# A change to a kernel

A Trainium2 kernel in raw Bass. Each change is traced through the code before it is run; then its result is given, and at the end why.

## The inputs

From the reference program:

~~~python
kernel_name = 'mk_conv_seq_d4_conv_nchw256_r4_854a8d'
~~~

The reference program's inputs, by name, type and shape:

~~~text
x: float32 [8, 64, 32, 32]
L0_conv_ln1_scale: float32 [64]
L0_conv_ln1_bias: float32 [64]
L0_conv_w_qkv: float32 [64, 192]
L0_conv_b_qkv: float32 [192]
L0_conv_w_proj: float32 [64, 64]
L0_conv_b_proj: float32 [64]
L0_conv_rel_bias_table: float32 [225, 8]
L0_conv_ln2_scale: float32 [64]
L0_conv_ln2_bias: float32 [64]
L0_conv_w_mlp1: float32 [64, 256]
L0_conv_b_mlp1: float32 [256]
L0_conv_w_mlp2: float32 [256, 64]
L0_conv_b_mlp2: float32 [64]
L1_conv_bias: float32 [64]
L1_conv_up_filter: float32 [12, 12]
L1_conv_down_filter: float32 [12, 12]
L2_conv_W_in: float32 [8, 32]
L2_conv_W_x: float32 [16, 33]
L2_conv_W_dt: float32 [1, 16]
L2_conv_b_dt: float32 [16]
L2_conv_A_logs: float32 [16, 16]
L2_conv_Ds: float32 [16]
L2_conv_W_out: float32 [16, 8]
L2_conv_gn_w: float32 [64]
L2_conv_gn_b: float32 [64]
L3_conv_ln_w: float32 [64]
L3_conv_ln_b: float32 [64]
L3_conv_skip_scale: float32 [1]
L3_conv_proj_w: float32 [64, 64]
L3_conv_proj_b: float32 [64]
L3_conv_in_w: float32 [64, 16]
L3_conv_conv_w: float32 [32, 1, 4]
L3_conv_conv_b: float32 [32]
L3_conv_xproj_w: float32 [36, 32]
L3_conv_dt_w: float32 [32, 4]
L3_conv_dt_b: float32 [32]
L3_conv_A_log: float32 [32, 16]
L3_conv_Dp: float32 [32]
L3_conv_out_w: float32 [16, 32]
L3_conv_fc1_w: float32 [256, 64]
L3_conv_fc1_b: float32 [256]
L3_conv_fc2_w: float32 [64, 256]
L3_conv_fc2_b: float32 [64]
~~~

## The kernel

This version passes the check below. Parts that the changes do not touch are left out, as marked.

~~~python
from contextlib import ExitStack
import numpy as np
import concourse.bass as bass
from concourse import mybir
F32 = mybir.dt.float32
F32R = mybir.dt.float32r
ALU = mybir.AluOpType
ACT = mybir.ActivationFunctionType
AX = mybir.AxisListType
ds = bass.ds
B, C, H, W = 8, 64, 32, 32
P = 128
# ... lines 13 to 49 left out
def wait(eng, sem, value):
    if isinstance(value, int) and value <= 0:
        return
    eng.wait_ge(sem, value)
def live(p, n):
    return not isinstance(p, int) or 0 <= p < n
# ... lines 56 to 183 left out
class Scope:
    def __init__(self, nc, ctx):
        self.nc, self.ctx = nc, ctx
    def sb(self, name, shape, dt=F32):
        return self.ctx.enter_context(self.nc.sbuf_tensor(name, shape, dt))
    def banks(self, name, n, shape=(P, N), dt=F32):
        return [self.ctx.enter_context(self.nc.psum_tensor(f"{name}{k}", list(shape), dt)) for k in range(n)]
    def sem(self, name):
        return self.nc.alloc_semaphore(name=name)
def reserve(nc, ctx, groups, tag=""):
    m = Scope(nc, ctx)
    found, tiles = {}, {}
    for group in groups:
        at, width = layout(CONST[group])
        t, loaded = m.sb(f"k_{group}{tag}", [P, width]), m.sem(f"k_{group}{tag}_in")
# ... lines 199 to 209 left out
def layernorm(nc, consts, tag, src, dst, scale_name, bias_name, arrived=None, shared=None):
    with ExitStack() as ctx:
# ... lines 212 to 216 left out
        centered, squared, var_done, logged, rstd_done, norm_done, out_done = (
            m.sem(tag + x) for x in ("centered", "squared", "var", "logged", "rstd", "norm", "out"))
# ... lines 219 to 251 left out
        def _(dve):
            dve.wait_ge(const_in, 16)
            for n in range(CHUNKS):
                dve.wait_ge(rstd_done, n + 1)
                dve.wait_ge(squared, n + 1)
                dve.tensor_tensor(normed[:, n % 2], center[n % DEEP][:], rstd[:, n % DEEP],
                                  ALU.mult).then_inc(norm_done, 1)
                dve.wait_ge(norm_done, n + 1)
                dve.tensor_scalar(dst[:, n * N:(n + 1) * N], normed[:, n % 2], c[scale_name], c[bias_name],
                                  ALU.mult, ALU.add).then_inc(out_done, 1)
# ... lines 262 to 266 left out
def attention(nc, consts, rel, rel_in, xn, x):
    with ExitStack() as ctx:
# ... lines 269 to 284 left out
        bias_done, zeroed, bq_done = (m.sem("a_" + x) for x in ("bias", "zeroed", "bq"))
        win_done, qk_done, v_done, q_out, k_out, v_out, y_done, x_done, mix_done = (
            m.sem("a_" + x) for x in ("win", "qk", "v", "qout", "kout", "vout", "y", "x", "mix"))
        keys_done, s_done, added, top_done, shifted, exp_done, inv_done, scaled_done, t_done, t_out, o_done = (
            m.sem("a_" + x) for x in ("keys", "s", "added", "top", "shifted", "exp", "inv", "scaled", "t", "tout", "o"))
        R = WROW
        LAG_Q, LAG_V, LAG_K, LAG_S, LAG_E, LAG_T, LAG_TO, LAG_O, LAG_N, LAG_M, LAG_Y = 1, 3, 3, 4, 5, 6, 6, 7, 9, 10, 11
# ... lines 292 to 413 left out
        def _(dve):
            dve.wait_ge(const_in, 16)
            dve.tensor_scalar(bq_scaled[:], c["bq"], float(HD) ** -0.5, None, ALU.mult).then_inc(bq_done, 1)
# ... lines 417 to 419 left out
            def body(s, u):
                p = s - LAG_V
                if u % R == LAG_V and live(p, PAIRS):
# ... lines 423 to 427 left out
                    for k2 in range(2):
                        dve.tensor_tensor(vals[:, par, :, 2 * k2:2 * k2 + 2],
                                          v[:, :, None, 32 * k2:32 * k2 + 32].to_broadcast([P, R * HALVES, 2, 32]),
                                          mask[:, None].to_broadcast([P, R * HALVES, 2, 32]),
                                          ALU.mult).then_inc(v_out, R // 2)
                p = s - LAG_S
                if live(p, PAIRS):
# ... lines 435 to 438 left out
                    dve.tensor_tensor(logit[:, b].rearrange("p a b -> p (a b)"), ps_s[b][:],
                                      bias[:].rearrange("p a b -> p (a b)"), ALU.add).then_inc(added, 1)
# ... lines 441 to 443 left out
                if (u - LAG_N) % R == R - 1 and live(p, PAIRS):
# ... lines 445 to 450 left out
                    dve.tensor_tensor(scaled[:], ps_o[par][:, 0:ROWCOLS], inv[:], ALU.mult).then_inc(scaled_done, R)
                p = s - LAG_Y
                if (u - LAG_Y) % R == R - 1 and live(p, PAIRS):
# ... lines 454 to 456 left out
                    dve.scalar_tensor_tensor(out=x[:, cols], in0=ps_o[par][:, 0:ROWCOLS], scalar=c["bp"], in1=x[:, cols],
                                             op0=ALU.add, op1=ALU.add).then_inc(x_done, R)
            skewed(dve, PAIRS, UN, PEEL, body)
        @block.gpsimd
        def _(pool):
            pool.memset(qs[:], 0.0).then_inc(zeroed, 1)
            pool.wait_ge(const_in, 16)
            def body(s, u):
                p = s - LAG_K
                if live(p, PAIRS):
# ... lines 467 to 469 left out
                    pool.tensor_tensor(keys[:, b],
                                       ks[:, par, None, w * WIN:(w + 1) * WIN].to_broadcast([P, HEADS, WIN]),
                                       c["kmask"][:, :, None].to_broadcast([P, HEADS, WIN]),
                                       ALU.mult).then_inc(keys_done, 1)
# ... lines 474 to 480 left out
def antialiased(nc, consts, x, xt, selr, ysel):
    with ExitStack() as ctx:
# ... lines 483 to 492 left out
        band_hi, band_lo, tp_done, pos_hi, tp_out, act_hi = (
            m.sem("f_" + t) for t in ("bandhi", "bandlo", "tp", "poshi", "tpout", "acthi"))
        up_done, lin_done, rect_done, clamped, act_done, acc_done, tile_done, back_done, x_done, tok_done, xt_done, split_done = (
            m.sem("f_" + t) for t in ("up", "lin", "rect", "clamped", "act", "acc", "tile", "back", "x", "tok", "xt", "split"))
        copied = m.sem("f_copied")
# ... lines 498 to 502 left out
        def _(pe):
# ... lines 504 to 530 left out
            def back(t):
# ... lines 532 to 546 left out
            for j in range(UPB + LAG + 2):
# ... lines 548 to 552 left out
                if rest == 0 and 0 <= t < TILES:
                    back(t)
# ... lines 555 to 593 left out
        def _(dve):
# ... lines 595 to 607 left out
            for j in range(UPB):
                dve.wait_ge(lin_done, j + 1)
                dve.scalar_tensor_tensor(out=rect[:, j % 2], in0=lin[:, j % 2], scalar=SLOPE, in1=lin[:, j % 2],
                                         op0=ALU.mult, op1=ALU.max).then_inc(rect_done, 1)
# ... lines 612 to 630 left out
            for t in range((UPB - 1 - KM - LAG - 2) // BLK + 1, TILES):
                put(t)
        @block.gpsimd
        def _(pool):
            for way in range(2):
                pool.wait_ge(band_hi, way + 1)
                pool.tensor_tensor(band_parts[:, way, 1], bands[way], band_parts[:, way, 0].bitcast(F32),
                                   ALU.subtract).then_inc(band_lo, 1)
STEPS = 64
UNROLL, PEEL = 8, 8
def prepare_a(m, tag, c, blocks_of_a):
    low, grown, neg = (m.sb(tag + t, [P, blocks_of_a]) for t in ("alow", "agrown", "aneg"))
    low_done, grown_done, neg_done = (m.sem(tag + t) for t in ("alowd", "agrownd", "anegd"))
    def on_vector(dve):
        dve.tensor_scalar(low[:], c["alog"], AMAX, None, ALU.min).then_inc(low_done, 1)
        dve.wait_ge(grown_done, 1)
        dve.tensor_scalar(neg[:], grown[:], -1.0, None, ALU.mult).then_inc(neg_done, 1)
    def on_scalar(act):
        act.wait_ge(low_done, 1)
        act.activation(grown[:], low[:], ACT.Exp).then_inc(grown_done, 1)
        act.wait_ge(neg_done, 1)
    return neg, on_vector, on_scalar
UNITS = 128
UNROLL2, PEEL2 = 16, 16
def skewed2(eng, body):
    for s in range(PEEL2):
        body(s, s)
    with eng.Fori(0, (UNITS - PEEL2) // UNROLL2) as r:
        for u in range(UNROLL2):
            body(r * UNROLL2 + (PEEL2 + u), u)
    for s in range(UNITS, UNITS + PEEL2):
        body(s, s % UNROLL2)
def scan2(nc, consts, x, xt, y, selr, ysel):
    with ExitStack() as ctx:
        m = Scope(nc, ctx)
        c, const_in = consts["l2"]
        NPX, PX = 2 * N // TOK, N // TOK
        wdt, bdt2, wskip = m.sb("s_wdtb", [P, P]), m.sb("s_bdt2", [P, 1]), m.sb("s_wskip", [P, HALVES, P])
        xp = m.sb("s_xp", [P, N])
        delta, du = m.sb("s_delta", [P, N]), m.sb("s_du", [P, N])
        ex, one, ln = (m.sb("s_" + t, [P, N]) for t in ("ex", "one", "ln"))
        negid = m.sb("s_negid", [P, P], F32R)
        parts_b, parts_c, parts_d, parts_u = (m.sb("s_parts" + t, [P, 2, 2, N], F32R) for t in "bcdu")
        fore, aft = m.sb("s_fore", [P, 2, NPX, TOK]), m.sb("s_aft", [P, 2, NPX, TOK])
        ahead, back = (m.sb("s_" + t, [P, 4, 2 * N]) for t in ("ahead", "back"))
        prod = m.sb("s_prod", [P, 2, 2 * N])
        bs, cs = m.sb("s_bs", [P, 2, 2, N]), m.sb("s_cs", [P, 4, 2, N])
        ps_d, ps_u = m.banks("s_pd", 1, (P, 2 * N))[0], m.banks("s_pu", 2, (P, 2 * N))
        ps_m, ps_y = (m.banks("s_p" + t, 1)[0] for t in "my")
        ready, zeroed = (m.sem("s_" + t) for t in ("ready", "zeroed"))
        xp_ps, xp_done, dt_ps, b_ps, c_ps, away_done, relu_done, ex_done, one_done, ln_done, grown_done, off_done, \
            log_done, delta_done, du_done, b_rest, c_rest = (m.sem("s_" + t) for t in (
                "xpps", "xpd", "dtps", "bps", "cps", "awayd", "relud", "exd", "oned", "lnd", "grownd", "offd",
                "logd", "deltad", "dud", "brest", "crest"))
        hi_d, hi_u, hi_b, hi_c, lo_d, lo_u, lo_b, lo_c = (
            m.sem("s_" + t) for t in ("hid", "hiu", "hib", "hic", "lod", "lou", "lob", "loc"))
        d_ps, fore_done, aft_done, u_rep, fed, ahead_done, back_done, prod_done, b_rep, b_copied, c_rep, \
            c_copied, y_part, y_done = (m.sem("s_" + t) for t in (
                "dps", "fored", "aftd", "urep", "fed", "aheadd", "backd", "prodd", "brepd", "bcop",
                "crepd", "ccop", "ypart", "ydone"))
# ... lines 691 to 702 stand in the diff
            def spread(banks, sels, images, parts):
                for part in range(2):
                    for bank, sel, image in zip(banks, sels, images):
                        rows = slice(image // 4 * 64, image // 4 * 64 + 64)
                        mm = pe.matmul(bank, selr[rows, sel * P:(sel + 1) * P], parts[rows, part], start=(part == 0),
                                       stop=(part == 1), tile_position=(image // 4 * 64, 0))
                return mm
            pe.matmul(ps_m[:], c["wxp"][:, 0:P], xt[:, 0:N], start=True, stop=True).then_inc(xp_ps, 8)
            pe.wait_ge(ready, 5)
            pe.wait_ge(xp_done, 8)
            pe.matmul(early_dt, wdt[:], xp[:], start=True, stop=True).then_inc(dt_ps, 8)
            pe.matmul(early_b, c["wb"], xp[:], start=True, stop=True).then_inc(b_ps, 8)
            pe.matmul(ps_y[:], c["wc"], xp[:], start=True, stop=True).then_inc(c_ps, 8)
            pe.wait_ge(hi_b, 8)
            pe.matmul(early_b, negid[:], parts_b[:, 0, 0], start=False, stop=True,
                      skip_group_check=True).then_inc(b_rest, 8)
            def body(s, u):
                k, par, gi = u % 8, u // 8, s - u % 8
                if isinstance(s, int) and s < 7:
                    return
                p, v = s - LAG_D, u - LAG_D
                def inputs():
                    half, j, g = place(v)
                    if v % 8 == 0:
                        pe.wait_ge(lo_u, p + 8)
                    wait(pe, back_done, p - 1)
                    bank = ps_u[v % 2]
                    spread((bank[:, 0:N], bank[:, N:2 * N]), (2 * j + g, 2 * j + 8 + g), (j, j + 4),
                           parts_u[:, half]).then_inc(u_rep, 1)
                if live(p, UNITS) and not (isinstance(s, int) and s == 8):
                    inputs()
                if k in (3, 4) and live(s, UNITS):
                    pe.wait_ge((hi_b, hi_c)[k - 3], gi + 8)
                    pe.matmul(ps_m[:], negid[:], (parts_b, parts_c)[k - 3][:, par, 0], start=False, stop=True,
                              skip_group_check=True).then_inc((b_rest, c_rest)[k - 3], 8)
                if live(p, UNITS):
                    if v % 8 == 0:
                        pe.wait_ge(lo_d, p + 8)
                    wait(pe, fore_done, p)
                    wait(pe, aft_done, p)
                    half, j, g = place(v)
                    spread((ps_d[:, 0:N], ps_d[:, N:2 * N]), (2 * j + g, 2 * j + 8 + g), (j, j + 4),
                           parts_d[:, half]).then_inc(d_ps, 1)
                if isinstance(s, int) and s == 8:
                    inputs()
                    pe.wait_ge(hi_c, 8)
                    pe.matmul(ps_y[:], negid[:], parts_c[:, 0, 0], start=False, stop=True,
                              skip_group_check=True).then_inc(c_rest, 8)
                q, w = s - LAG_B, u - LAG_B
                def states(i):
                    half, j, second = place(w)
                    bank = ps_m[:]
                    if w % 8 == second and i == 0:
                        pe.wait_ge((lo_b, lo_c)[second], q - second + 8)
                    if isinstance(q, int) and q == 0 and i == 1:
                        bank = early_dt
                        pe.wait_ge(relu_done, 8)
                    elif i == 1:
                        pe.wait_ge((b_copied, c_copied)[second], q - second + 1)
                    else:
                        if 1 <= k <= 4 and live(s, UNITS):
                            pe.wait_ge((xp_done, relu_done, lo_b, lo_c)[k - 1], gi + 8)
                        if second:
                            pe.wait_ge(b_copied, q + 1)
# ... lines 767 to 776 left out
                if live(o, UNITS):
                    _, j, g = place(u - LAG_Y)
                    if (u - LAG_Y) % 8 == 0:
                        wait(pe, y_done, o)
                        off = 8 * o if isinstance(o, int) else o * 8
# ... lines 782 to 785 left out
                    if isinstance(o, int) and o == UNITS - 1:
# ... lines 787 to 800 left out
                if k < 4 and live(s, UNITS):
                    if live(q, UNITS):
                        if w % 2:
                            pe.wait_ge(c_copied, q + 1)
                        else:
                            pe.wait_ge(b_copied, q + 2)
# ... lines 807 to 813 left out
                        pe.wait_ge(relu_done, gi + 8)
                        pe.matmul(ps_m[:], c["wb"], xp[:], start=True, stop=True).then_inc(b_ps, 8)
                    if k == 3:
                        pe.wait_ge(lo_b, gi + 8)
                        pe.matmul(ps_m[:], c["wc"], xp[:], start=True, stop=True).then_inc(c_ps, 8)
            skewed2(pe, body)
        @block.scalar
        def _(act):
            act.preload_act_table_set("natural_log_exp_and_others")
            act.wait_ge(xp_ps, 8)
            act.activation(xp[:].rearrange("p (n t) -> p n t", t=TOK),
                           ps_m[:].rearrange("p (t n) -> p n t", t=TOK), ACT.Copy).then_inc(xp_done, 8)
            act.wait_ge(dt_ps, 8)
            act.activation(ex[:], early_dt, ACT.Abs, bias=bdt2[:, 0:1]).then_inc(away_done, 8)
            act.activation(delta[:], early_dt, ACT.Relu, bias=bdt2[:, 0:1]).then_inc(relu_done, 8)
            act.wait_ge(away_done, 8)
            act.activation(ex[:], ex[:], ACT.Exp, scale=-1.0).then_inc(ex_done, 8)
            a_on_scalar(act)
            act.wait_ge(ex_done, 8)
            act.activation(one[:], ex[:], ACT.Copy, bias=1.0).then_inc(one_done, 8)
            act.wait_ge(one_done, 8)
            act.activation(ln[:], one[:], ACT.Ln).then_inc(ln_done, 8)
            act.wait_ge(ln_done, 8)
            act.activation(one[:], one[:], ACT.Copy, bias=-1.0).then_inc(grown_done, 8)
            act.wait_ge(b_ps, 8)
            act.activation(parts_b[:, 0, 0], early_b, ACT.Copy).then_inc(hi_b, 8)
            act.wait_ge(b_rest, 8)
            act.activation(parts_b[:, 0, 1], early_b, ACT.Copy).then_inc(lo_b, 8)
            act.wait_ge(delta_done, 8)
            act.activation(parts_d[:, 0, 0], delta[:], ACT.Copy).then_inc(hi_d, 8)
            def body(s, u):
                k, par, gi = u % 8, u // 8, s - u % 8
                if isinstance(s, int) and s < 7:
                    return
                def high_u():
                    act.wait_ge(du_done, gi + 8)
                    wait(act, u_rep, gi - 8)
                    act.activation(parts_u[:, par, 0], du[:], ACT.Copy).then_inc(hi_u, 8)
                o = s - LAG_E
                if (u - LAG_E) % 8 == 7 and live(o, UNITS):
                    act.wait_ge(y_part, o + 1)
                    off = (o - 7) * 8
                    act.activation(y[:].rearrange("p h (b n) -> p b h n", n=HW)[:, :, :, ds(off, PX)],
                                   ps_y[:].rearrange("p (b h n) -> p b h n", h=HALVES, n=PX),
                                   ACT.Copy).then_inc(y_done, 8)
                p, v = s - LAG_D, u - LAG_D
                q, w = s - LAG_B, u - LAG_B
                rates = ps_d[:].rearrange("p (n t) -> p n t", t=TOK)
                def states(i):
                    second, buf = w % 2, w % (4 + 4 * (w % 2)) // 2
                    if live(q, UNITS):
                        act.wait_ge((b_rep, c_rep)[second], q - second + i + 1)
                        if second:
                            wait(act, prod_done, q - 7)
                        else:
                            wait(act, fed, q - 2)
                        bank = early_dt if isinstance(q, int) and q == 0 and i == 1 else ps_m[:]
                        act.activation((bs, cs)[second][:, buf, i], bank,
                                       ACT.Copy).then_inc((b_copied, c_copied)[second], 1)
                if k in (3, 4) and live(s, UNITS):
# ... lines 874 to 879 stand in the diff
                    wait(act, ahead_done, p - 1)
                    act.activation(fore[:, b, :, 1:], rates[:, :, 1:], ACT.Exp,
                                   scale=aneg[:, g:g + 1]).then_inc(fore_done, 1)
                if isinstance(s, int) and s == 8:
                    act.wait_ge(c_ps, 8)
                    act.activation(parts_c[:, 0, 0], ps_y[:], ACT.Copy).then_inc(hi_c, 8)
                    act.wait_ge(c_rest, 8)
                    act.activation(parts_c[:, 0, 1], ps_y[:], ACT.Copy).then_inc(lo_c, 8)
                states(0)
                if live(p, UNITS):
                    wait(act, back_done, p - 1)
                    act.activation(aft[:, b, :, :TOK - 1], rates[:, :, :TOK - 1], ACT.Exp,
                                   scale=aneg[:, g:g + 1]).then_inc(aft_done, 1)
                if isinstance(s, int) and s == 7:
                    high_u()
                states(1)
                if not live(s, UNITS) or (isinstance(s, int) and s < 8):
                    return
                if k == 0:
                    act.wait_ge(xp_ps, gi + 8)
                    wait(act, c_ps, gi)
                    wait(act, du_done, gi)
                    act.activation(xp[:].rearrange("p (n t) -> p n t", t=TOK),
                                   ps_m[:].rearrange("p (t n) -> p n t", t=TOK), ACT.Copy).then_inc(xp_done, 8)
                if k == 1:
                    act.wait_ge(dt_ps, gi + 8)
                    wait(act, delta_done, gi)
                    act.activation(ex[:], ps_m[:], ACT.Abs, bias=bdt2[:, 0:1]).then_inc(away_done, 8)
                    wait(act, du_done, gi)
                    wait(act, hi_d, gi)
                    wait(act, lo_d, gi)
                    act.activation(delta[:], ps_m[:], ACT.Relu, bias=bdt2[:, 0:1]).then_inc(relu_done, 8)
                    act.wait_ge(away_done, gi + 8)
                    act.activation(ex[:], ex[:], ACT.Exp, scale=-1.0).then_inc(ex_done, 8)
                if k == 2:
                    act.wait_ge(b_ps, gi + 8)
                    wait(act, b_rep, gi - 8)
                    act.activation(parts_b[:, par, 0], ps_m[:], ACT.Copy).then_inc(hi_b, 8)
                    act.wait_ge(ex_done, gi + 8)
                    act.activation(one[:], ex[:], ACT.Copy, bias=1.0).then_inc(one_done, 8)
                if k == 3:
                    act.wait_ge(c_ps, gi + 8)
                    wait(act, c_rep, gi - 8)
                    act.activation(parts_c[:, par, 0], ps_m[:], ACT.Copy).then_inc(hi_c, 8)
                    act.wait_ge(one_done, gi + 8)
                    act.activation(ln[:], one[:], ACT.Ln).then_inc(ln_done, 8)
                    act.wait_ge(ln_done, gi + 8)
                    act.activation(one[:], one[:], ACT.Copy, bias=-1.0).then_inc(grown_done, 8)
                if k == 5:
                    act.wait_ge(delta_done, gi + 8)
                    wait(act, d_ps, gi - 8)
                    act.activation(parts_d[:, par, 0], delta[:], ACT.Copy).then_inc(hi_d, 8)
                if k == 6:
                    high_u()
            skewed2(act, body)
        @block.vector
        def _(dve):
            dve.wait_ge(const_in, 16)
            dve.tensor_scalar(wdt[:], c["wdt"], c["wx0"], None, ALU.mult).then_inc(ready, 1)
            dve.tensor_scalar(bdt2[:], c["bdt"], 2.0, None, ALU.mult).then_inc(ready, 1)
            for h in range(HALVES):
                dve.scalar_tensor_tensor(out=wskip[:, h], in0=c["wxp"][:, h * P:(h + 1) * P], scalar=2.0,
                                         in1=c["dskrow"], op0=ALU.mult, op1=ALU.mult).then_inc(ready, 1)
            dve.tensor_copy(negid[:], c["negid"]).then_inc(ready, 1)
            a_on_vector(dve)
            dve.wait_ge(zeroed, 2)
            def body(s, u):
# ... lines 947 to 965 stand in the diff
                if isinstance(p, int) and p == UNITS - 1:
                    dve.wait_ge(ahead_done, UNITS)
                    dve.wait_ge(back_done, UNITS)
                    dve.tensor_tensor(ahead[:, v % 4], ahead[:, v % 4], back[:, v % 4], ALU.add).then_inc(last_sum, 1)
                    dve.wait_ge(last_sum, 1)
                    dve.wait_ge(c_copied, UNITS)
                    dve.wait_ge(y_part, UNITS - 2)
                    dve.tensor_tensor(prod[:, 1], ahead[:, v % 4], cs[:, v % 8 // 2].rearrange("p i n -> p (i n)"),
                                      ALU.mult).then_inc(last_done, 1)
                if not (isinstance(s, int) and s < 8):
                    return
                if s == 4:
                    dve.wait_ge(grown_done, 8)
                    dve.tensor_tensor(ex[:], ex[:], one[:], ALU.subtract).then_inc(off_done, 8)
                    dve.wait_ge(off_done, 8)
                    dve.wait_ge(ln_done, 8)
                    dve.tensor_tensor(ex[:], ln[:], ex[:], ALU.add).then_inc(log_done, 8)
                    dve.wait_ge(log_done, 8)
                    dve.wait_ge(relu_done, 8)
                    dve.tensor_tensor(delta[:], delta[:], ex[:], ALU.add).then_inc(delta_done, 8)
                if s == 5:
                    dve.wait_ge(delta_done, 8)
                    dve.wait_ge(xp_done, 8)
                    dve.tensor_tensor(du[:], delta[:], xp[:], ALU.mult).then_inc(du_done, 8)
                if s == 6:
                    dve.wait_ge(hi_d, 8)
                    dve.tensor_tensor(parts_d[:, 0, 1], delta[:], parts_d[:, 0, 0].bitcast(F32),
                                      ALU.subtract).then_inc(lo_d, 8)
                if s == 7:
                    dve.wait_ge(hi_u, 8)
                    dve.tensor_tensor(parts_u[:, 0, 1], du[:], parts_u[:, 0, 0].bitcast(F32),
                                      ALU.subtract).then_inc(lo_u, 8)
# ... lines 998 to 1003 stand in the diff
                k, par, gi = u % 8, u // 8, s - u % 8
                first = isinstance(s, int) and s < 8
                p, v = s - LAG_P, u - LAG_P
                f, z = s - LAG_S, u - LAG_S
# ... lines 1008 to 1013 stand in the diff
                        pool.wait_ge(c_copied, p + 2)
                    wait(pool, y_part, p - 1)
# ... lines 1016 to 1023 stand in the diff
                    pool.wait_ge(off_done, gi + 8)
                    pool.wait_ge(ln_done, gi + 8)
                    pool.tensor_tensor(ex[:], ln[:], ex[:], ALU.add).then_inc(log_done, 8)
                    pool.wait_ge(log_done, gi + 8)
                    pool.wait_ge(relu_done, gi + 8)
                    pool.tensor_tensor(delta[:], delta[:], ex[:], ALU.add).then_inc(delta_done, 8)
                if k == 5 and live(s, UNITS) and not first:
                    pool.wait_ge(delta_done, gi + 8)
                    pool.wait_ge(xp_done, gi + 8)
                    wait(pool, hi_u, gi)
                    wait(pool, lo_u, gi)
                    pool.tensor_tensor(du[:], delta[:], xp[:], ALU.mult).then_inc(du_done, 8)
                if k == 6 and live(s, UNITS) and not first:
                    pool.wait_ge(hi_d, gi + 8)
                    wait(pool, d_ps, gi - 8)
                    pool.tensor_tensor(parts_d[:, par, 1], delta[:], parts_d[:, par, 0].bitcast(F32),
                                       ALU.subtract).then_inc(lo_d, 8)
                if k == 7 and live(s, UNITS) and not first:
                    pool.wait_ge(hi_u, gi + 8)
                    wait(pool, u_rep, gi - 8)
                    pool.tensor_tensor(parts_u[:, par, 1], du[:], parts_u[:, par, 0].bitcast(F32),
                                       ALU.subtract).then_inc(lo_u, 8)
            skewed2(pool, body)
def gated(nc, consts, tag, group, src, y, func, dst, sums=None):
    with ExitStack() as ctx:
        m = Scope(nc, ctx)
        c, const_in = consts[group]
        gate, gated_y = m.sb(tag + "gate", [P, 4, N]), m.sb(tag + "gy", [P, 2, HALVES, N])
        ps_z, ps_o = m.banks(tag + "psz", 4), m.banks(tag + "pso", 2)
        z_done, gate_done, gy_done, o_done, dst_done = (
            m.sem(tag + t) for t in ("zd", "gated", "gyd", "od", "dstd"))
        block = ctx.enter_context(nc.Block())
        units = [(n, h) for n in range(CHUNKS) for h in range(HALVES)]
        @block.tensor
        def _(pe):
            pe.wait_ge(const_in, 16)
            for k in range(CHUNKS + 1):
                if k < CHUNKS:
                    wait(pe, gate_done, 2 * k - 2)
                    for h in range(HALVES):
                        rows = slice(h * C, (h + 1) * C)
                        mm = pe.matmul(ps_z[2 * k % 4 + h][:], c["wz"][rows, h * P:(h + 1) * P],
                                       src[rows, k * N:(k + 1) * N], start=True, stop=True, tile_position=(h * C, 0))
                    mm.then_inc(z_done, 2)
                if k >= 1:
                    n = k - 1
                    pe.wait_ge(gy_done, 2 * k)
                    wait(pe, dst_done, n - 1)
                    for h in range(HALVES):
                        mm = pe.matmul(ps_o[n % 2][h * C:(h + 1) * C], c["wo"], gated_y[:, n % 2, h], start=True,
                                       stop=True, tile_position=(0, h * C))
                    mm.then_inc(o_done, 1)
        @block.scalar
        def _(act):
            for k in range(len(units)):
                act.wait_ge(z_done, k + 1)
                wait(act, gy_done, k - 3)
                act.activation(gate[:, k % 4], ps_z[k % 4][:], func).then_inc(gate_done, 1)
        @block.vector
        def _(dve):
            dve.wait_ge(const_in, 16)
            def finish(n):
                dve.wait_ge(o_done, n + 1)
                cols = slice(n * N, (n + 1) * N)
                if sums is None:
                    dve.scalar_tensor_tensor(out=dst[:, cols], in0=src[:, cols], scalar=c["skip"],
                                             in1=ps_o[n % 2][:], op0=ALU.mult, op1=ALU.add).then_inc(dst_done, 1)
                else:
                    dve.tensor_scalar(dst[:, cols], ps_o[n % 2][:], 1.0, 0.0, ALU.mult, ALU.add,
                                      accum_out=sums[:, n:n + 1]).then_inc(dst_done, 1)
            for k, (n, h) in enumerate(units):
                dve.wait_ge(gate_done, k + 1)
                wait(dve, o_done, n - 1)
                dve.tensor_tensor(gated_y[:, n % 2, h], y[:, h, n * N:(n + 1) * N], gate[:, k % 4],
                                  ALU.mult).then_inc(gy_done, 1)
# ... lines 1099 to 1101 left out
def normed_mlp(nc, consts, tag, group, src, xn, scale_name, bias_name, x, mixed=None, out=None):
    with ExitStack() as ctx:
# ... lines 1104 to 1115 left out
        centered, squared, var_done, logged, rstd_done, norm_done, out_done = (
            m.sem(tag + t) for t in ("centered", "squared", "var", "logged", "rstd", "norm", "out"))
        proj_done, mixed_done, resid_done = (m.sem(tag + t) for t in ("proj", "mixed", "resid"))
        hid_done, gelu_done, tot_done, bias_done, res_done, stored, w1_hi, w1_lo, hi_done, lo_done = (
            m.sem(tag + t) for t in ("hid", "gelu", "tot", "bias", "res", "stored", "w1hi", "w1lo", "hi", "lo"))
        w2 = c["w2"].rearrange("p (k n) -> p k n", n=C)
        fed = mixed_done if project else out_done
# ... lines 1123 to 1185 left out
        def _(act):
# ... lines 1187 to 1189 left out
            def high(n):
                act.wait_ge(fed, n + 1)
# ... lines 1192 to 1219 left out
        def _(dve):
# ... lines 1221 to 1223 left out
            dve.tensor_tensor(bias[:], c["b2"], c["l1b"], ALU.add).then_inc(bias_done, 1)
# ... lines 1225 to 1229 left out
            def mix(n):
                cols = slice(n * N, (n + 1) * N)
                dve.wait_ge(proj_done, n + 1)
                dve.scalar_tensor_tensor(out=mixed[:, cols], in0=ps_proj[n % 2][:], scalar=c["pjb"], in1=x[:, cols],
                                         op0=ALU.add, op1=ALU.add).then_inc(mixed_done, 1)
            for n in range(CHUNKS):
# ... lines 1236 to 1239 left out
                dve.tensor_tensor(normed[:, n % 2], center[n % 4][:], rstd[:, n % 2], ALU.mult).then_inc(norm_done, 1)
                dve.wait_ge(norm_done, n + 1)
                dve.tensor_scalar(xn[:, n * N:(n + 1) * N], normed[:, n % 2], ln[scale_name], ln[bias_name],
                                  ALU.mult, ALU.add).then_inc(out_done, 1)
# ... lines 1244 to 1250 left out
            for n in range(CHUNKS + 1):
                if n + 1 < CHUNKS:
                    low(n + 1)
                if n >= 1:
# ... lines 1255 to 1259 left out
                    dve.scalar_tensor_tensor(out=x[:, cols], in0=total[j % 2][:], scalar=bias[:, 0:1],
                                             in1=x[:, cols], op0=ALU.add, op1=ALU.add).then_inc(res_done, 1)
        @block.gpsimd
        def _(pool):
            if project:
                for n in range(CHUNKS):
                    cols = slice(n * N, (n + 1) * N)
                    pool.wait_ge(mixed_done, n + 1)
                    pool.tensor_tensor(x[:, cols], mixed[:, cols], x[:, cols], ALU.add).then_inc(resid_done, 1)
def normed_convolve3(nc, consts, src, sums, x, xn, xc):
    with ExitStack() as ctx:
# ... lines 1271 to 1285 left out
        total_done, mean_ps, mean_done, square_done, var_ps, g_logged, g_rstd_done, gain_done, shift_done, \
            offset_done, scaled_done, scaled_late, x_done = (m.sem("g_" + t) for t in (
                "totald", "meanps", "meand", "squared", "varps", "logged", "rstdd", "gaind", "shiftd",
                "offsetd", "scaledd", "scaledl", "xd"))
        centered, squared, var_done, logged, rstd_done, norm_done, out_done = (
            m.sem("c_" + t) for t in ("centered", "squared", "var", "logged", "rstd", "norm", "out"))
        folded_done, w_hi, w_lo, zeroed, hi_done, lo_done, conv_done, silu_done = (
            m.sem("c_" + t) for t in ("foldedd", "whi", "wlo", "zeroed", "hi", "lo", "convd", "silud"))
# ... lines 1294 to 1298 left out
        def _(pe):
# ... lines 1300 to 1318 left out
            for u, (n, h) in enumerate(units):
# ... lines 1320 to 1324 left out
                for back in range(taps):
                    for part in range(2):
                        mm = pe.matmul(banks[u % 4][:], w[:, part, taps - 1 - back],
                                       parts[:, h, bl, at - back:at - back + N], start=(back == 0 and part == 0),
                                       stop=(back == taps - 1 and part == 1))
# ... lines 1330 to 1376 left out
        def _(dve):
            pairs = sums.rearrange("p (b k) -> p k b", k=HW // N)
            dve.tensor_tensor(total[:], pairs[:, 0], pairs[:, 1], ALU.add).then_inc(total_done, 1)
            dve.wait_ge(mean_ps, 1)
            dve.tensor_scalar(means[:], ps_m, -1.0 / HW, None, ALU.mult).then_inc(mean_done, 1)
            dve.wait_ge(const_in, 16)
            for k in range(taps):
                dve.tensor_tensor(folded[:, k], c["wxi"], c["convw"][:, k * P:(k + 1) * P],
                                  ALU.mult).then_inc(folded_done, 1)
# ... lines 1386 to 1388 left out
            dve.tensor_scalar(gain[:], g_rstd[:], g["gnw"], None, ALU.mult).then_inc(gain_done, 1)
            dve.wait_ge(mean_done, 1)
            dve.wait_ge(gain_done, 1)
            dve.tensor_tensor(shift[:], means[:], gain[:], ALU.mult).then_inc(shift_done, 1)
            dve.wait_ge(shift_done, 1)
            dve.tensor_scalar(offset[:], shift[:], g["gnb"], None, ALU.add).then_inc(offset_done, 1)
            def add(bl):
                if bl < 2:
                    dve.wait_ge(scaled_done, bl + 1)
                else:
                    dve.wait_ge(scaled_late, bl - 1)
                cols = slice(bl * HW, (bl + 1) * HW)
                dve.tensor_tensor(x[:, cols], x[:, cols], scaled[:, bl], ALU.add).then_inc(x_done, 1)
# ... lines 1402 to 1406 left out
            add(0)
            add(1)
# ... lines 1409 to 1411 left out
            for n in range(CHUNKS):
# ... lines 1413 to 1417 left out
                dve.tensor_tensor(normed[:, n % 2], center[n % 4][:], rstd[:, n % 2], ALU.mult).then_inc(norm_done, 1)
                dve.wait_ge(norm_done, n + 1)
                dve.tensor_scalar(xn[:, n * N:(n + 1) * N], normed[:, n % 2], ln["lnw"], ln["lnb"],
                                  ALU.mult, ALU.add).then_inc(out_done, 1)
                if n in (1, 2):
                    add(n + 1)
# ... lines 1424 to 1426 left out
        def _(pool):
# ... lines 1428 to 1430 left out
            for bl in range(2, BL):
                pool.tensor_scalar(scaled[:, bl], src[:, bl * HW:(bl + 1) * HW], gain[:, bl:bl + 1],
                                   offset[:, bl:bl + 1], ALU.mult, ALU.add).then_inc(scaled_late, 1)
# ... lines 1434 to 1442 left out
def scan3(nc, consts, xc, selr, ysel):
    with ExitStack() as ctx:
# ... lines 1445 to 1450 left out
        bs, cs = (m.sb("r_" + t, [P, 2, 2, 2 * N]) for t in ("bs", "cs"))
        ps_d, ps_u = m.banks("r_pd", 1, (P, 2 * N))[0], m.banks("r_pu", 2, (P, 2 * N))
        ps_m, ps_y = (m.banks("r_p" + t, 1)[0] for t in "my")
        w_ps, w_done, ready, last_done, y_late = (m.sem("r_" + t) for t in ("wps", "wd", "ready", "lastd", "ylate"))
        dt_ps, bc_ps, bc_rest, away_done, relu_done, ex_done, one_done, ln_done, grown_done, off_done, log_done, \
            delta_done, du_done = (m.sem("r_" + t) for t in (
                "dtps", "bcps", "bcrest", "awayd", "relud", "exd", "oned", "lnd", "grownd", "offd", "logd", "deltad",
                "dud"))
        hi_d, hi_u, hi_bc, lo_d, lo_u, lo_bc = (m.sem("r_" + t) for t in ("hid", "hiu", "hibc", "lod", "lou", "lobc"))
        d_ps, decayed, u_rep, fed, scanned, multiplied, s_rep, s_copied, y_part, y_done = (
            m.sem("r_" + t) for t in ("dps", "decayed", "urep", "fed", "scanned", "mult", "srep", "scop", "ypart",
                                      "ydone"))
        aneg, a_on_vector, a_on_scalar = prepare_a(m, "r_", c, 4)
        LAG_B, LAG_E, LAG_D, LAG_A, LAG_P, LAG_Y, LAG_V = 12, 16, 17, 18, 19, 20, 21
        EARLY = 16
        SLOTS = [0], [1], [2, 3], [4], [], [], [5, 6], [7]
        early = (ps_m[:], ps_y[:]), (ps_u[1][:, 0:N], ps_u[1][:, N:2 * N])
# ... lines 1468 to 1472 left out
        def scratch(s):
            if isinstance(s, int) and 8 <= s < EARLY:
                return state[:, 2, 0:N], state[:, 2, N:2 * N], state[:, 3, 0:N], state[:, 3, N:2 * N], decay[:, 3, 0:N]
            return delta[:], du[:], ex[:], one[:], ln[:]
        def columns(first, width):
            if isinstance(first, int):
# ... lines 1479 to 1481 left out
        def _(pe):
# ... lines 1483 to 1493 left out
            def body(s, u):
                k, par, gi = u % 8, u // 16, s - u % 8
                if isinstance(s, int) and s < LAG_B:
                    return
                p, e = s - LAG_D, s - LAG_E
                jobs = []
                if live(p, UNITS):
                    half, _, q, g = cells(u - LAG_D)
                    if (u - LAG_D) % 16 == 0:
                        pe.wait_ge(lo_u, p + 16)
                    wait(pe, scanned, p - 1)
                    jobs.append((ps_u[(u - LAG_D) % 2], parts_u[:, half], q, g, u_rep))
# ... lines 1506 to 1520 left out
                if k == 2 and live(s, UNITS) and not (isinstance(s, int) and s < EARLY):
# ... lines 1522 to 1526 left out
                for slot in SLOTS[(u - LAG_B) % 8] if live(begun, UNITS) else ():
# ... lines 1528 to 1534 left out
                    if isinstance(w, int) and w < 8:
# ... lines 1536 to 1548 left out
                if k < 2 and live(s, UNITS) and not (isinstance(s, int) and s < EARLY):
# ... lines 1550 to 1557 left out
                if z % 2 == 1 and live(o, UNITS):
# ... lines 1559 to 1561 left out
                    if isinstance(o, int) and o == UNITS - 1:
# ... lines 1563 to 1579 left out
        def _(act):
# ... lines 1581 to 1617 left out
            def body(s, u):
                if isinstance(s, int) and s < LAG_B:
                    return
                if isinstance(s, int) and s == 14:
# ... lines 1622 to 1630 left out
                if k == 2 and live(s, UNITS) and not (isinstance(s, int) and s < EARLY):
# ... lines 1632 to 1636 left out
                for slot in SLOTS[(u - LAG_B) % 8] if live(begun, UNITS) else ():
# ... lines 1638 to 1641 left out
                    wait(act, (fed, multiplied)[which], w - slot - 8)
                    bank = (ps_m, ps_y)[w % 2] if isinstance(w, int) and w < 8 else ps_m
                    act.activation((bs, cs)[which][:, phase, qi, chunk * N:(chunk + 1) * N], bank[:],
                                   ACT.Copy).then_inc(s_copied, 1)
                o, z = s - LAG_V, (u - LAG_V) % UNROLL3
                if z % 8 == 7 and live(o, UNITS):
                    phase = z % 16 // 8
                    act.wait_ge(y_part, o + 1)
                    last = isinstance(o, int) and o == UNITS - 1
# ... lines 1651 to 1656 left out
                if not live(s, UNITS) or (isinstance(s, int) and s < EARLY):
# ... lines 1658 to 1680 left out
                if k == 6:
                    act.wait_ge(du_done, gi + 8)
                    wait(act, u_rep, gm - 16)
# ... lines 1684 to 1686 left out
        def _(dve):
            dve.wait_ge(const_in, 16)
            dve.tensor_scalar(place[:].rearrange("p a b -> p (a b)"), c["place"], c["dp"], None,
                              ALU.mult).then_inc(ready, 1)
            dve.tensor_copy(negid[:], c["negid"]).then_inc(ready, 1)
            a_on_vector(dve)
            def body(s, u):
                p, v = s - LAG_A, u - LAG_A
                if live(p, UNITS):
                    _, phase, q, _ = cells(v)
                    dve.wait_ge(u_rep, p + 1)
                    if v % 8 < 2:
                        dve.wait_ge(s_copied, p + 2 + v % 8)
                    feed = ps_u[v % 2]
                    dve.tensor_tensor(feed[:], feed[:], bs[:, phase, q // 2], ALU.mult).then_inc(fed, 1)
                    dve.wait_ge(fed, p + 1)
                    dve.wait_ge(decayed, p + 1)
                    wait(dve, y_part, p - 3)
                    dve.tensor_tensor_scan(state[:, v % 4], decay[:, v % 4], feed[:], 0.0, ALU.mult,
                                           ALU.add).then_inc(scanned, 1)
                if isinstance(p, int) and p == UNITS - 1:
                    dve.wait_ge(scanned, UNITS)
                    dve.tensor_tensor(state[:, v % 4], state[:, v % 4], cs[:, phase, q // 2], ALU.mult).then_inc(last_done, 1)
# ... lines 1710 to 1713 left out
                if not (isinstance(s, int) and s < EARLY):
# ... lines 1715 to 1717 left out
                if k == 3:
# ... lines 1719 to 1722 left out
                    dve.tensor_tensor(ex, ln, ex, ALU.add).then_inc(log_done, 8)
                    dve.wait_ge(log_done, gi + 8)
                    dve.wait_ge(relu_done, gi + 8)
                    dve.tensor_tensor(delta, delta, ex, ALU.add).then_inc(delta_done, 8)
                if k == 4:
                    dve.wait_ge(delta_done, gi + 8)
                    dve.tensor_tensor(du, delta, xc[:, columns(gi, N)], ALU.mult).then_inc(du_done, 8)
# ... lines 1730 to 1739 left out
        def _(pool):
            def body(s, u):
# ... lines 1742 to 1744 left out
                if live(p, UNITS - 1):
# ... lines 1746 to 1749 left out
                    pool.tensor_tensor(state[:, v % 4], state[:, v % 4], cs[:, phase, q // 2],
                                       ALU.mult).then_inc(multiplied, 1)
                if not live(s, UNITS) or (isinstance(s, int) and s < EARLY):
                    return
                if k == 3:
# ... lines 1755 to 1758 left out
                    pool.tensor_tensor(ex[:], ln[:], ex[:], ALU.add).then_inc(log_done, 8)
                    pool.wait_ge(log_done, gi + 8)
                    pool.wait_ge(relu_done, gi + 8)
                    pool.tensor_tensor(delta[:], delta[:], ex[:], ALU.add).then_inc(delta_done, 8)
                if k == 4:
# ... lines 1764 to 1766 left out
                    pool.tensor_tensor(du[:], delta[:], xc[:, columns(gi, N)], ALU.mult).then_inc(du_done, 8)
# ... lines 1768 to 1772 left out
                if k == 7:
                    pool.wait_ge(hi_u, gi + 8)
                    wait(pool, u_rep, gm - 16)
# ... lines 1776 to 1795 left out
def program(nc, dram, out):
    with ExitStack() as kept:
# ... lines 1798 to 1800 left out
        arrived, rel_in = [m.sem(f"x_in{bl}") for bl in range(BL)], m.sem("rel_in")
# ... lines 1802 to 1853 left out
~~~

## The check

Each version is built for the chip and then run in the instruction-level simulator with its race detector on. The run must end, and the outputs must be finite and agree with the reference within bounds. A version can fail by a data race, a semaphore race, a deadlock, NaN or inf, wrong values, a read of memory that it has not written, or a refusal by the build. The simulator fills memory that was never written with NaN and refuses most reads of bytes that still belong to an earlier tile.

## Change 1, to the kernel above

~~~diff
--- before.py
+++ after.py
@@ -691,12 +691,18 @@
         early_dt, early_b = ps_u[1][:, 0:N], ps_u[1][:, N:2 * N]
         last_sum, last_done = m.sem("s_lasts"), m.sem("s_lastd")
         summed = [m.sem("s_summed" + t) for t in "01"]
+        u_copied, pool_fed = m.sem("s_ucop"), m.sem("s_poolfed")
+        tick = m.sb("s_tick", [P, 1])
         aneg, a_on_vector, a_on_scalar = prepare_a(m, "s_", c, 2)
         LAG_B, LAG_D, LAG_A, LAG_S, LAG_P, LAG_Y, LAG_E = 7, 8, 9, 10, 12, 13, 14
         block = ctx.enter_context(nc.Block())
         def place(u):
             u %= UNROLL2
             return u // 8, (0, 2, 1, 3)[u % 8 // 2], u % 2
+        def by_pool(p, v):
+            return v % 8 in (0, 2) and live(p, UNITS) and not (isinstance(p, int) and p < 2)
+        def pooled(p, v):
+            return p + v % 8
         @block.tensor
         def _(pe):
             pe.wait_ge(const_in, 16)
@@ -874,6 +880,10 @@
                     act.wait_ge((b_rest, c_rest)[k - 3], gi + 8)
                     act.activation((parts_b, parts_c)[k - 3][:, par, 1], ps_m[:],
                                    ACT.Copy).then_inc((lo_b, lo_c)[k - 3], 8)
+                if by_pool(p, v):
+                    act.wait_ge(u_rep, p + 1)
+                    wait(act, summed[0], 8 * p - 16)
+                    act.activation(back[:, v % 4], ps_u[0][:], ACT.Copy).then_inc(u_copied, 4)
                 if live(p, UNITS):
                     b, g = v % 2, place(v)[2]
                     act.wait_ge(d_ps, p + 1)
@@ -947,19 +957,24 @@
                 p, v = s - LAG_A, u - LAG_A
                 if live(p, UNITS):
                     b, buf = v % 2, v % 4 // 2
-                    dve.wait_ge(u_rep, p + 1)
-                    if v % 2 == 0:
-                        dve.wait_ge(b_copied, p + 2)
-                    feed = ps_u[b]
-                    dve.tensor_tensor(feed[:], feed[:], bs[:, buf].rearrange("p i n -> p (i n)"),
-                                      ALU.mult).then_inc(fed, 1)
-                if live(p, UNITS):
                     f, a = fore[:, b].rearrange("p n t -> p (n t)"), aft[:, b].rearrange("p n t -> p (n t)")
-                    dve.wait_ge(fed, p + 1)
+                    if by_pool(p, v):
+                        feed = back[:, v % 4]
+                        dve.wait_ge(pool_fed, pooled(p, v))
+                    else:
+                        dve.wait_ge(u_rep, p + 1)
+                        if v % 2 == 0 or v % 8 in (1, 3):
+                            dve.wait_ge(b_copied, p - v % 2 + 2)
+                        feed = ps_u[b]
+                        dve.tensor_tensor(feed[:], feed[:], bs[:, buf].rearrange("p i n -> p (i n)"),
+                                          ALU.mult).then_inc(fed, 2 if by_pool(p - 1, v - 1) else 1)
+                        dve.wait_ge(fed, p + 1)
                     dve.wait_ge(fore_done, p + 1)
                     wait(dve, prod_done, p - 3)
                     dve.tensor_tensor_scan(ahead[:, v % 4], f, feed[:], 0.0, ALU.mult, ALU.add).then_inc(ahead_done, 1)
                     dve.wait_ge(aft_done, p + 1)
+                    if by_pool(p, v):
+                        dve.wait_ge(ahead_done, p + 1)
                     wait(dve, summed[b], 8 * (p - b) - 16)
                     dve.tensor_tensor_scan(back[:, v % 4, ::-1], a[:, ::-1], feed[:, ::-1], 0.0, ALU.mult,
                                            ALU.add).then_inc(back_done, 1)
@@ -998,6 +1013,7 @@
             skewed2(dve, body)
         @block.gpsimd
         def _(pool):
+            pool.memset(tick[:], 0.0)
             pool.memset(fore[:, :, :, 0:1], 0.0).then_inc(zeroed, 1)
             pool.memset(aft[:, :, :, TOK - 1:TOK], 0.0).then_inc(zeroed, 1)
             def body(s, u):
@@ -1008,6 +1024,18 @@
                 if live(f, UNITS - 1):
                     pool.wait_ge(ahead_done, f + 1)
                     pool.wait_ge(back_done, f + 1)
+                n, w = s - LAG_D, u - LAG_D
+                feeds = by_pool(n, w)
+                def add():
+                    pool.dma_start(ahead[:, z % 4], back[:, z % 4], accum_op=ALU.add).then_inc(summed[z % 2], 16)
+                if feeds:
+                    if live(f, UNITS - 1):
+                        pool.tensor_tensor(tick[:], tick[:], tick[:], ALU.mult)
+                        add()
+                    pool.wait_ge(b_copied, n + 2)
+                    pool.wait_ge(u_copied, pooled(n, w))
+                    pool.tensor_tensor(back[:, w % 4], back[:, w % 4], bs[:, w % 4 // 2].rearrange("p i n -> p (i n)"),
+                                       ALU.mult).then_inc(pool_fed, 4)
                 if live(p, UNITS - 1):
                     b, buf = v % 2, v % 8 // 2
                     if v % 2 == 0:
@@ -1016,8 +1044,8 @@
                     pool.wait_ge(summed[b], 8 * (p - b) + 16)
                     pool.tensor_tensor(prod[:, b], ahead[:, v % 4], cs[:, buf].rearrange("p i n -> p (i n)"),
                                        ALU.mult).then_inc(prod_done, 1)
-                if live(f, UNITS - 1):
-                    pool.dma_start(ahead[:, z % 4], back[:, z % 4], accum_op=ALU.add).then_inc(summed[z % 2], 16)
+                if live(f, UNITS - 1) and not feeds:
+                    add()
                 if k == 4 and live(s, UNITS) and not first:
                     pool.wait_ge(grown_done, gi + 8)
                     pool.tensor_tensor(ex[:], ex[:], one[:], ALU.subtract).then_inc(off_done, 8)
~~~

### Trace

**Step 1. The hunks.**
- Setup adds semaphores `u_copied` and `pool_fed`, SBUF tensor `tick` [P,1], and helpers `by_pool` and `pooled`.
- Scalar adds a copy of `ps_u[0]` into `back[:, v % 4]`. It waits on `u_rep` and `summed[0]` and adds 4 to `u_copied`.
- Vector: pooled units take `feed` from `back` after `pool_fed`. Other units multiply in PSUM, `fed` sometimes steps by 2, and there are extra `b_copied` and `ahead_done` waits.
- Pool start: memset of `tick`.
- Pool body: in feeding steps, `tick` multiply, then `add()`, then the multiply of `back` by `bs`, all before the `prod` block.
- Pool end: the accumulate DMA now stands there only when `not feeds`.

**Step 2. Which units, and do the counts agree?** `by_pool` holds for p = 2, 8, 10, 16, 18, ... and not for 0. `pooled` gives 4, 8, 12, 16, 20. Each copy and each pool multiply adds 4, so the totals after these units are 4, 8, 12, 16, 20. Each has a single incrementing engine. The last pooled unit is 122, and `pooled` gives 124. Five units up to 18 give 20; the pattern continues to 31 units and 124. They agree.

**Step 3. Does `fed` keep its meaning?** Unit 0 gives 1, unit 1 gives 2, unit 2 gives nothing, unit 3 adds 2 and gives 4. The wait `fed, p + 1` at p=3 needs 4. Scalar reuses `bs` for q after `fed >= q - 2`. For q=6 that is 4, reached by unit 3's multiply, which Vector issues after waiting `pool_fed` for unit 2. So Pool's read of that `bs` buffer is finished too. For odd units 1 and 3 (mod 8), `b_copied` is asked for p+1, the value after the pair (p-1, p). This closes.

**Step 4. `ps_u[0]`.** Scalar reads it after `u_rep >= p + 1`. PE rewrites it for unit p+2 after `back_done >= p + 1`, which comes after `pool_fed`, which comes after `u_copied`. Scalar may read PSUM, and Pool touches only SBUF (`back`, `bs`). The operands are legal.

**Step 5. `back[:, v % 4]` early writes.** The last reader of the slot is the DMA of unit p-4. `summed[0]` after even unit f stands at 8f+16, so unit p-4 gives 8p-16, the value quoted. For p=2 it is 0, and slot 2 is new. The back scan then works in place, element for element, after `ahead_done >= p + 1` has finished the other reader of `feed`. By value this is sound. Whether the value proves that the right DMA has landed is left for step 8.

**Step 6. A cycle?** At step s Pool waits for `u_copied` of unit s-8. Scalar makes it at step s after `u_rep` (PE, step s, needing `back_done` of unit s-10, Vector step s-1) and after the DMA of unit s-12 (Pool step s-2). PE's `lo_u` wait at s%8=0 rests on Pool at step s-1. The y evacuation rests on `y_part` from PE step s-1, fed by `prod` from Pool step s-2. Vector takes `pool_fed` at step s+1. Everything points backwards, so no deadlock appears.

**Step 7. `tick`.** It is written by the memset with no semaphore. The first multiply is at s=10 (n=2, f=0), after `ahead_done >= 1`. Vector reached that past `zeroed >= 2`, which the later memsets signalled. The Trainium skill describes the Pool queue as strict FIFO. Its warning about Pool cores concerns partitions written by a different core, and here each core touches its own partitions. Later `tick` multiplies (s=16, 18) are separated from the earlier ones by round trips through Vector. This is no convincing race.

**Step 8. The moved DMA.** Before the change, step s ran in the order: waits for unit f = s-10; `pool.wait_ge(summed[b], 8 * (p - b) + 16)` with p = s-12; `prod`; then the DMA of unit s-10. Units s-12 and s-10 have the same parity, so they share a semaphore. That wait therefore guaranteed that the earlier DMA had fully landed before the next one on its semaphore was issued.

In a feeding step, `add()` stands ahead of that wait. By hand:
- Step 14 (k=6, not feeding): f=4. DMA of unit 4 is issued at the end and takes `summed[0]` from 32 to 48.
- Step 15: DMA of unit 5, on `summed[1]`. The `prod` of unit 3 waits on `summed[1]`.
- Step 16 (n=8, feeding): waits `ahead_done >= 7` and `back_done >= 7`, then `tick`, then the DMA of unit 6 on `summed[0]`. Only afterwards does the `prod` of unit 4 wait for `summed[0] >= 48`.

Is there another path that proves DMA 4 complete before DMA 6 is issued? Vector's scan of unit 6 waits `summed[0] >= 32`, which is unit 2. Its `prod_done >= 3` covers unit 2 as well. Scalar's new wait for 48 at p=8 is signalled to Pool through `u_copied`, which Pool reads after `add()`. The `tick` multiply waits on no DMA. No path exists.

So DMAs 4 and 6 may be in flight together, and the waits for 48 (Pool's `prod`, Scalar's copy, Vector's back scan) can be met by a mixture of their increments. The Trainium skill's DMA page says exactly this: sixteen engines finish independently, two in-flight DMAs sharing a semaphore can satisfy a wait early, and placing both on the same queue is not a substitute for the wait. Putting even and odd units on separate semaphores fits the passing design, in which neighbouring units do overlap.

**Step 9. A middle trip and the end.** At s=18 the DMA of unit 8 follows unit 6, issued at step 16, with no wait for 64 between. In the loop the same happens at every k=0 and k=2. At s=130 (n=122) f=120 follows 118 likewise. It is not a boundary accident. At s=10, f=0 has no predecessor, so the first exposure is s=16.

**Step 10. Consequent data hazard.** If 48 is met early, `prod` reads `ahead[:, 0]` while DMA 4 is still writing it, and Scalar overwrites `back[:, 0]` while DMA 4 still reads it. That follows from the same fault. In simulated time the earlier DMA may well finish first, so values might stay right; the missing order on the semaphore is structural.

**Step 11. Weighing.** Counts, slots, PSUM use and liveness hold. The one strong fault is the same-semaphore overlap created by `add()` moving ahead of the `summed` wait, first at step 16. The forecast is a semaphore race. The remaining doubt is whether the detector treats Pool-queue DMAs as finishing in order; a `tick` complaint is a distant second.

Verdict before the run: it fails with a semaphore race (chance of passing: 23 in 100).

### Result

The version failed with a semaphore race.

~~~text
SemaphoreRace: Activation (I-5099) waits for semaphore $154 s_summed0 >= 48, which can be met by Pool (I-5976) (incremented it to 48) and also by Pool (I-5999) (incremented it to 64): on hardware the wait may pass after either.
~~~

## Trying a fix

Step 8 found it. Activation's `s_summed0 >= 48` is Scalar's copy at p=8; Pool's increment to 48 is unit 4's DMA, that to 64 unit 6's. Before a feeding `add()`, Pool must wait for unit f-2's full count, `8 * f`. Non-feeding steps already do, through `prod`.

~~~diff
--- before.py
+++ after.py
@@ -1031,4 +1031,5 @@
                 if feeds:
                     if live(f, UNITS - 1):
+                        wait(pool, summed[0], 8 * f)
                         pool.tensor_tensor(tick[:], tick[:], tick[:], ALU.mult)
                         add()
~~~

In feeding steps f is even, and `summed[0]` stands at 8f once unit f-2 has landed. The added wait puts every increment to 8f+16 after the counted ones, so 64 can no longer stand in for 48. The awaited DMA was issued two steps earlier, so no cycle arises, and f=0 skips the wait. No count changes. The doubt left is a hidden data race, on `tick` or on `back`. Chance of passing: 87 in 100.

The patched version passed the check.

The run confirms that waiting for `8 * f` ahead of a feeding `add()` removes the race, and that neither doubt in the forecast, `tick` or `back`, drew a complaint. It was not run on a chip. The patch cures the fault. It gives up the overlap between the DMAs of units f-2 and f at feeding steps; the rest of the change stays. In those steps f is always even, so `summed[1]` needs no such line.

## Why change 1 failed

Two DMAs in flight on one semaphore can meet a wait meant for the first by mixing their partial increments; this is the rule of the Trainium skill's DMA page. Before the change, `pool.wait_ge(summed[b], 8 * (p - b) + 16)` ran ahead of each DMA that had a predecessor on its semaphore.

A chip would be exposed too: the page reports stale data on trn2 from this pattern. Here an early pass lets Scalar overwrite `back[:, 0]` while DMA 4 may still read it (not run).

The trace in hindsight. The forecast was right. Step 8 decided it, and it holds: it compared the old position of the DMA with the new one and listed Scalar's copy among the waits exposed. Recounted, and holding: 31 pooled units and a total of 124 in step 2, `fed` reaching 4 at unit 3 in step 3, 8p-16 in step 5, and 32 for unit 6's back scan in step 8.

The message settles the doubt in step 11 about Pool-queue DMAs finishing in order, as far as this wait goes: for the two increments of `s_summed0` that can meet it, the checker does not assume it. The `tick` lines named there as a distant second stand unchanged in the patched version, so the checker has no complaint about them.

To carry over. When a DMA is moved ahead of a semaphore wait on its own queue, check whether that wait was what proved the previous DMA on the same semaphore complete before this one is issued.
